# A change to a kernel

A Trainium2 kernel in Tile for eight cores. Each change is traced through the code before it is run; then its result is given, and at the end why.

## The inputs

From the reference program:

~~~python
kernel_name = 'mk_audio_tower_d1_tok_audfeat768_r4_c40f69'
~~~

The reference program's inputs, by name, type and shape, before any split over the cores:

~~~text
x: bfloat16 [64, 256, 192]
L0_tok_Wq: bfloat16 [8, 16]
L0_tok_bq: bfloat16 [8]
L0_tok_Wkv: bfloat16 [16, 16]
L0_tok_bkv: bfloat16 [8]
L0_attn_Wq: bfloat16 [192, 768]
L0_attn_Wk: bfloat16 [192, 192]
L0_attn_Wv: bfloat16 [192, 192]
L0_attn_Wo: bfloat16 [768, 192]
L0_ffn_in_weight: bfloat16 [768, 192]
L0_ffn_in_bias: bfloat16 [768]
L0_ffn_out_weight: bfloat16 [768, 192]
~~~

## The kernel

This version passes the check below.

~~~python
import numpy as np
import ml_dtypes
from concourse import mybir
import concourse.bass as bass
from concourse.libnrt import PhysicalAddress, get_dma_mask_from_physical, logical_to_physical_core_id
BF = mybir.dt.bfloat16
F32 = mybir.dt.float32
A = mybir.AluOpType
AF = mybir.ActivationFunctionType
X = mybir.AxisListType.X
N_LOC, D, T, HID = 8, 192, 128, 768
NH, NKV, HD = 12, 3, 64
ATTN_SCALE = float((HD * 4 / 12) ** (-0.5))
TOK_SCALE = float(1.0 / np.sqrt(np.float32(D)))
HUM = 24
def input_shard_spec():
    return {"x": (("core_a", "core_b", "hbm"), None, None)}
def _tables():
    p = np.arange(128)
    ident = np.eye(128, dtype=np.float32)
    same = (p[:, None] // 8) == (p[None, :] // 8)
    mask = np.where(same, 0.0, -1e30).astype(np.float32)
    bd = ((p[:, None] // 16) == np.arange(8)[None, :]).astype(np.float32)
    inv = 1.0 / (10000.0 ** (np.arange(0, HD, 2, dtype=np.float32) / HD))
    fr = np.outer(np.arange(T, dtype=np.float32), inv.astype(np.float32)).astype(np.float32)
    cos, sin = np.cos(fr), np.sin(fr)
    ck = np.concatenate([cos, cos], 1)
    sk = np.concatenate([sin, -sin], 1)
    cq = np.concatenate([ck, ck], 1).T
    sq = np.concatenate([sk, sk], 1).T
    sel = np.zeros((128, 24), np.float32)
    sel[:24] = np.eye(24)
    oh = (p[:, None] % 8 == np.arange(8)[None, :]).astype(np.float32)
    ones = np.ones((128, 1), np.float32)
    parts = [sel, bd, oh, ones, ident, mask, cq, sq, ck, sk]
    offs, o = [], 0
    for a in parts:
        offs.append((o, o + a.shape[1]))
        o += a.shape[1]
    return np.concatenate(parts, 1).astype(ml_dtypes.bfloat16), offs, offs[5][1]
ORDER = """
vp.0 qk.0 qk.1 qTe.0 ve.0:S vp.1 qTe.1 kTe.0:S qt.0 ve.1:S kTe.1:V hum.3 lt.0 qe.0:V hum.2 lt.1 pT.0 qt.1 qk.2
pT.1 qe.1:V av.0 hum.1 av.1 qTe.2 vp.2 rc.1 rc.0 ve.2:S h.1 kTe.2:S h.0 bn.1 hum.12 lt.2 qt.2 bn.0 vp.3 pT.2
ag.1 qk.3 qe.2:S ag.0 av.2 ln.1 ln.0 qTe.3 hum.1 qk.4 ex.1 ve.3:S rc.2 qTe.4 z.1:P ex.0 kTe.3:S hum.6 qt.3 h.2
qe.3:S kTe.4:V hum.3 lt.3 qt.4 bn.2 z.0:P pT.3 hum.2 lt.4 qe.4:S zt.1 ag.2 av.3 pT.4 vp.4 zTe.1:S rc.3 hum.1
vp.5 ln.2 h.3 ve.4:S zt.0 q.1 bn.3 ex.2 ve.5:S zTe.0:V z.2:V av.4 ag.3 qk.6 qb.1:S rc.4 zt.2 q.0 h.4 qTe.6
ln.3 zTe.2:S qswap.1 bn.4 qk.5 ex.3 qc.1:V kTe.6:S qt.6 q.2 qb.0:S z.3:V qTe.5 qe.6:S zt.3 ag.4 lt.6 qc.0:P
kTe.5:V qb.2:S qswap.0 zTe.3:V lt.5 qt.5 ln.4 q.3 pT.6 qc.2:V ex.4 pT.5 z.4:V av.5 qe.5:V vp.6 qb.3:S qk.7
rc.5 qswap.2 h.5 vp.7 qs.1:P qTe.7 ve.6:S kv.1 bn.5 ve.7:S av.6 kTe.7:V kve.1:S rc.6 ag.5 qc.3:V lt.7 ln.5
qt.7 zt.4 k2.1:P qswap.3 pT.7 h.6 ex.5 qe.7:S qs.0:V av.7 z.5:P kv.0 zTe.4:V rc.7 kv.3 qa.1:V kve.0:S q.4 h.7
k1.1:P kve.3:S bn.6 k1.0:P qs.2:V zt.5 kv.2 qb.4:S kr.1:P zTe.5:V wt.1 qa.2:V kve.2:S kv.5 bn.7 qswap.4 k2.3:P
wte.1:S q.5 k1.3:V ag.7 qs.3:V k2.2:P kve.5:S k2.0:V kt.1 qa.3:V wt.0 ln.7 kr.3:P kte.1:S kv.4 qb.5:V ex.7
wte.0:S s1.1 kr.0:P kt.3 z.7:V e1.1 qswap.5 qa.0:V s0.1 k2.5:P kte.3:S zt.7 ag.6 qc.5:V kt.0 e0.1 k1.2:P s0.3
kte.0:V qs.4:V k1.5:P ln.6 zTe.7:V kve.4:S s0.0 kr.2:P qc.4:V ex.6 e0.3 kr.5:V o0.1 o1.1 k2.4:V z.6:P kv.7
r0.1 qa.4:V e0.0 kt.2 q.7 r1.1 n0.1 qs.5:P kve.7:S kte.2:V n1.1 s1.0 qb.7:S kt.5 k1.7:V k1.4:V ot.1 e1.0
kte.5:V qswap.7 k2.7:P zt.6 qc.7:V s0.2 zTe.6:S ote.1:V s1.2 kr.4:P e0.2 o0.0 qa.5:V o1.0 kv.6 r0.0 kr.7:V
wom.1 e1.2 n0.0 kve.6:S q.6 r1.0 h2e.1 n1.0 k2.6:P o0.2 bn2.1 qb.6:S s0.5 k1.6:P r0.2 ag2.1 n0.2 ot.0 va2.1:P
e0.5 kr.6:P kt.4 qswap.6 qs.7:V kt.7 o1.2 ote.0:V s1.5 kte.4:S rs2.1 s1.3 r1.2 kte.7:S qa.7:V qc.6:P kt.6 e1.3
wom.0 n1.2 e1.5 kte.6:V o0.3 h2e.0 ot.2 r0.3 bn2.0 o1.3 z2.1:P ote.2:S o0.5 n0.3 s0.4 ag2.0 s1.4 r1.3 r0.5
e0.4 va2.0:V o1.5 n1.3 qs.6:P wom.2 r1.5 n0.5 ot.3 e1.4 h2e.2 s0.7 n1.5 ote.3:S z2t.1 rs2.0 bn2.2 s1.7 z2e.1:S
qa.6:V o0.4 z2.0:P e0.7 ot.5 ag2.2 r0.4 wom.3 va2.2:V n0.4 e1.7 rs2.2 ote.5:V o1.4 z2t.0 s1.6 h2e.3 s0.6
z2.2:P z2e.0:V e1.6 bn2.3 o0.7 wom.5 r1.4 e0.6 ag2.3 r0.7 n1.4 va2.3:P f1a.0 rs2.3 h2e.5 n0.7 z2.3:P bn2.5
o0.6 z2t.2 ag2.5 ot.4 r0.6 z2e.2:V va2.5:P f1b.0 n0.6 rs2.5 ote.4:V z2t.3 o1.6 ga.0 o1.7 z2e.3:V z2.5:V wom.4
r1.7 r1.6 n1.7 gb.0 z2t.5 f1b.2 n1.6 z2e.5:S f1a.2 range_flag.0 gb.2 h2e.4 range_sum.0 ot.6 bn2.4 ga.2
range_row.0 f2.0 ag2.4 ote.6:V spread.0 f2.1 va2.4:V oo.0 rs2.4 f2.3 oo.1 z2.4:P f2.2 oo.3 ot.7 oo.2 z2t.4
wom.6 ote.7:V send.0 z2e.4:V wom.7 h2e.6 bn2.6 f1b.4 h2e.7 ag2.6 f1a.4 bn2.7 gb.4 va2.6:P ag2.7 rs2.6 va2.7:V
rs2.7 z2.6:V ga.4 z2t.6 z2.7:V z2e.6:S z2t.7 f2.4 z2e.7:S f2.5 oo.4 f1b.6 oo.5 f1a.6 gb.6 ga.6 f2.6 f2.7 oo.6
oo.7
""".split()
def kernel(tc, ins, outs):
    nc = tc.nc
    V, S, P, PE = nc.vector, nc.scalar, nc.gpsimd, nc.tensor
    x, out = ins["x"], outs[0]
    tab, offs, split = _tables()
    cst = nc.inline_tensor(tab, name="cst_tab")
    from contextlib import ExitStack
    with ExitStack() as es:
        cp = es.enter_context(tc.sbuf_pool(name="const", bufs=1))
        wk = es.enter_context(tc.sbuf_pool(name="work", bufs=2))
        ps = es.enter_context(tc.psum_pool(name="ps", bufs=4))
        pbig = es.enter_context(tc.psum_pool(name="pbig", bufs=2))
        def bank(shape, dt=F32):
            return ps.tile(shape, dt, name="mm", tag="mm")
        wsmall = cp.tile([24, 16], BF, name="wsmall")
        nc.sync.dma_start(out=wsmall[0:8, :], in_=ins["L0_tok_Wq"][:, :])
        nc.scalar.dma_start(out=wsmall[8:24, :], in_=ins["L0_tok_Wkv"][:, :])
        S.preload_act_table_set("natural_log_exp_and_others")
        ct = cp.tile([128, split], BF, name="ct")
        nc.sync.dma_start(out=ct[:], in_=cst[:, 0:split])
        xs = cp.tile([128, N_LOC, 2, D], BF, name="xs")
        def load_x(a, b):
            nc.sync.dma_start(out=xs[:, a:b], in_=x[a:b].rearrange("n (h p) d -> p n h d", h=2))
        load_x(0, 1)
        b_b = cp.tile([128, 2, 8], BF, name="b_b")
        nc.sync.dma_start(out=b_b[:, 0], in_=ins["L0_tok_bq"][None, :].broadcast_to([128, 8]))
        load_x(1, 2)
        nc.sync.dma_start(out=b_b[:, 1], in_=ins["L0_tok_bkv"][None, :].broadcast_to([128, 8]))
        load_x(2, 4)
        load_x(4, 6)
        load_x(6, 8)
        wkv = cp.tile([96, 2, 384], BF, name="wkv")
        nc.sync.dma_start(out=wkv[:, :, 0:192], in_=ins["L0_attn_Wk"][:, :].rearrange("(c p) f -> p c f", c=2))
        nc.sync.dma_start(out=wkv[:, :, 192:384], in_=ins["L0_attn_Wv"][:, :].rearrange("(c p) f -> p c f", c=2))
        wq = cp.tile([96, 2, HID], BF, name="wq")
        nc.sync.dma_start(out=wq[:], in_=ins["L0_attn_Wq"][:, :].rearrange("(c p) f -> p c f", c=2))
        ct2 = cp.tile([128, tab.shape[1] - split], BF, name="ct2")
        nc.sync.dma_start(out=ct2[:], in_=cst[:, split:])
        win = cp.tile([128, 6, D], BF, name="win")
        nc.sync.dma_start(out=win[:], in_=ins["L0_ffn_in_weight"][:, :].rearrange("(p c) f -> p c f", p=128))
        wo = cp.tile([128, 6, D], BF, name="wo")
        nc.sync.dma_start(out=wo[:], in_=ins["L0_attn_Wo"][:, :].rearrange("(p c) f -> p c f", p=128))
        winT = cp.tile([97, 2, HID], BF, name="winT")
        nc.sync.dma_start(out=winT[96:97, 0].rearrange("p (c f) -> p c f", c=6),
                          in_=ins["L0_ffn_in_bias"][None, :].rearrange("o (f c) -> o c f", c=6))
        wout = cp.tile([128, 6, D], BF, name="wout")
        nc.sync.dma_start(out=wout[:], in_=ins["L0_ffn_out_weight"][:, :].rearrange("(p c) f -> p c f", p=128))
        sel, bd, oh, ones, ident, mask = [ct[:, a:b] for a, b in offs[:6]]
        cq, sq, ck, sk = [ct2[:, a - split:b - split] for a, b in offs[6:]]
        zero = cp.tile([128, T], BF, name="zero")
        V.memset(zero[:], 0.0)
        idle = pbig.tile([128, T], F32, name="idle", tag="sc")
        def hum(k):
            for _ in range(k):
                PE.matmul(idle[:], lhsT=zero[:], rhs=zero[:], start=True, stop=True)
        hum(HUM)
        eps = cp.tile([128, 1], F32, name="eps")
        V.memset(eps[:], 1e-5)
        bw_ps = bank([128, 24])
        wrep = cp.tile([24, 8, 16], BF, name="wrep")
        V.tensor_copy(wrep[:], wsmall[:, :][:, None, :].broadcast_to([24, 8, 16]))
        PE.matmul(bw_ps[:], lhsT=wrep[:].rearrange("p b t -> p (b t)"), rhs=sel[0:24, :], start=True, stop=True)
        hum(7)
        bdqk = cp.tile([128, 2, 64], BF, name="bdqk")
        bdv = cp.tile([128, 2, 128], BF, name="bdv")
        V.memset(bdv[:], 0.0)
        bdm = bd[:, :, None].broadcast_to([128, 8, 8])
        for j, dsts in enumerate(((bdqk[:, 0],), (bdqk[:, 1],), (bdv[:, 0, 0:64], bdv[:, 1, 64:128]))):
            for dst in dsts:
                V.scalar_tensor_tensor(dst.rearrange("p (b s) -> p b s", s=8),
                                       bw_ps[:, j * 8:(j + 1) * 8][:, None, :].broadcast_to([128, 8, 8]),
                                       TOK_SCALE if j == 0 else 1.0, bdm, A.mult, A.mult)
        bqs = cp.tile([128, 8, 8], F32, name="bqs")
        V.tensor_scalar(bqs[:], b_b[:, 0][:, None, :].broadcast_to([128, 8, 8]), TOK_SCALE, None, A.mult)
        bvf = cp.tile([128, 1], F32, name="bvf")
        bsel = cp.tile([128, 8], F32, name="bsel")
        h_all = cp.tile([128, N_LOC, D], BF, name="h_all")
        h2 = cp.tile([128, N_LOC, D], BF, name="h2")
        rcp = cp.tile([128, N_LOC, NH + 1], F32, name="rcp")
        kT = cp.tile([128, N_LOC, NKV, T], BF, name="kT")
        kva = cp.tile([128, N_LOC, 2 * NKV, 65], BF, name="kva")
        va = kva[:, :, NKV:]
        P.memset(va[:, :, :, 64:65], 1.0)
        v_all = cp.tile([128, N_LOC, D + 1], BF, name="v_all")
        P.memset(v_all[:, :, D:D + 1], 1.0)
        z2T = cp.tile([97, 2, N_LOC, T], BF, name="z2T")
        o_sb = cp.tile([128, N_LOC, D], BF, name="o_sb")
        P.tensor_tensor(bsel[:], b_b[:, 1], oh, A.mult)
        V.tensor_reduce(bvf[:], bsel[:], X, A.add)
        P.memset(winT[96:97, 1], 0.0)
        P.memset(z2T[96:97], 1.0)
        mhalf = cp.tile([128, 1], F32, name="mhalf")
        P.memset(mhalf[:], -0.5)
        ctx = [dict() for _ in range(N_LOC)]
        ops = {}
        safe_mode = [False]
        def op(cost, deps=(), alloc=None, uses=(), each=range(N_LOC), kind=None, key=None):
            def deco(fn):
                for n in each:
                    nm = lambda d: d if "." in d else f"{d}.{n}"
                    ops[f"{key or fn.__name__}.{n}"] = (cost, [nm(d) for d in deps], alloc, [nm(u) for u in uses], n, kind, fn)
                return fn
            return deco
        def cols(c):
            return {"PE": 0.515 * c}
        def copy(e, dst, src):
            (S.copy if e == "S" else V.tensor_copy)(dst, src)
        def vec(e):
            return V if e == "V" else P
        X_AT = (3700, 4400, 5850, 5850, 6950, 6950, 8050, 8050)
        for n in range(N_LOC):
            ops[f"xin.{n}"] = ({"-": X_AT[n]}, [], None, [], n, None, None)
        for i, (nm, at) in enumerate((("wkv", 8860), ("wq", 9730), ("ct2", 10030), ("win", 10930), ("wo", 11820), ("wout", 13060), ("bq", 4200), ("bv", 4700))):
            ops["in." + nm] = ({"-": at}, [], None, [], 0, None, None)
        @op(cols(512), ["xin"], "mm")
        def qk(n, e):
            t = bank([96, 2, 2, 128])
            for hf in range(2):
                for c in range(2):
                    PE.matmul(t[:, c, hf], lhsT=xs[:, n, hf, c * 96:(c + 1) * 96],
                              rhs=bdqk[:].rearrange("p a b -> p (a b)"), start=True, stop=True)
            ctx[n]["qk"] = t[:].rearrange("p c h f -> p (c h) f")
        @op({"V": 335}, ["qk", "in.bq"], None, ["qk"])
        def qTe(n, e):
            t = wk.tile([96, 2, 128], BF, name="qT", bufs=8)
            V.tensor_tensor(t[:].rearrange("p c (h f) -> p (c h) f", h=2), ctx[n]["qk"][:, :, 0:64],
                            bqs[0:96].rearrange("p b s -> p (b s)")[:, None, :].broadcast_to([96, 4, 64]), A.add)
            ctx[n]["qT"] = t
        @op({"S": 264, "V": 300}, ["qk", "qTe"], None, ["qk"])
        def kTe(n, e):
            t = wk.tile([96, 2, 128], BF, name="kTt", bufs=8)
            copy(e, t[:].rearrange("p c (h f) -> p (c h) f", h=2), ctx[n]["qk"][:, :, 64:128])
            ctx[n]["kTt"] = t
        @op(cols(384), ["xin"], "mm")
        def vp(n, e):
            t = bank([128, D])
            for hf in range(2):
                PE.matmul(t[:], lhsT=bdv[:, hf], rhs=xs[:, n, hf], start=hf == 0, stop=hf == 1)
            ctx[n]["vp"] = t
        @op({"S": 304, "V": 325}, ["vp", "in.bv"], None, ["vp"])
        def ve(n, e):
            if e == "V":
                V.tensor_scalar(v_all[:, n, 0:D], ctx[n]["vp"][:], bvf[:], None, A.add)
            else:
                S.activation(v_all[:, n, 0:D], ctx[n]["vp"][:], AF.Identity, bias=bvf[:])
        @op(cols(192), ["qTe"], "mm")
        def qt(n, e):
            t = bank([128, 2, 96], BF)
            for c in range(2):
                PE.transpose(t[:, c], ctx[n]["qT"][:, c], ident[0:96, 0:96])
            ctx[n]["qt"] = t
        @op({"S": 211, "V": 160}, ["qt"], None, ["qt"])
        def qe(n, e):
            q = wk.tile([128, D], BF, name="q", bufs=8)
            copy(e, q[:], ctx[n]["qt"][:].rearrange("p c d -> p (c d)"))
            ctx[n]["q"] = q
        @op(cols(384), ["qTe", "kTe"], "mm")
        def lt(n, e):
            c_ = ctx[n]
            nmx = None
            if safe_mode[0]:
                L = bank([128, T])
                PE.matmul(L[:], lhsT=ident, rhs=mask, start=True, stop=False)
                for c in range(2):
                    PE.matmul(L[:], lhsT=c_["qT"][:, c], rhs=c_["kTt"][:, c], start=False, stop=c == 1)
                nmx = wk.tile([128, 1], BF, name="nm", bufs=2)
                V.tensor_reduce(nmx[:], L[:], X, A.max, negate=True)
            t = bank([128, T])
            PE.matmul(t[:], lhsT=ident, rhs=mask, start=True, stop=False)
            for c in range(2):
                PE.matmul(t[:], lhsT=c_["kTt"][:, c], rhs=c_["qT"][:, c], start=False,
                          stop=c == 1 and nmx is None)
            if nmx is not None:
                PE.matmul(t[:], lhsT=nmx[:].broadcast_to([128, 128]), rhs=ident, start=False, stop=True)
            c_["lt"] = t
        @op({"S": 158}, ["lt"], None, ["lt"], kind="exp")
        def pT(n, e):
            t = wk.tile([128, T], BF, name="pT", bufs=8)
            S.activation(t[:], ctx[n]["lt"][:], AF.Exp)
            ctx[n]["pT"] = t
        @op(cols(193), ["pT", "ve"], "mm")
        def av(n, e):
            t = bank([128, D + 1])
            PE.matmul(t[:], lhsT=ctx[n]["pT"][:], rhs=v_all[:, n], start=True, stop=True)
            ctx[n]["av"] = t
        @op({"V": 71}, ["av"])
        def rc(n, e):
            V.reciprocal(rcp[:, n, NH:NH + 1], ctx[n]["av"][:, D:D + 1])
        @op({"V": 329}, ["av", "rc", "qe"], None, ["av"])
        def h(n, e):
            V.scalar_tensor_tensor(h_all[:, n], ctx[n]["av"][:, 0:D], rcp[:, n, NH:NH + 1], ctx[n]["q"][:], A.mult, A.add)
        def stats(n, key, src):
            ctx[n][key] = wk.tile([128, 6], F32, name=key, bufs=8)
            V.bn_stats(ctx[n][key][:], src)
        def aggregate(n, key, st):
            ctx[n][key] = wk.tile([128, 2], F32, name=key, bufs=8)
            V.bn_aggr(ctx[n][key][:], ctx[n][st][:])
        @op({"V": 269}, ["h"])
        def bn(n, e):
            stats(n, "st", h_all[:, n])
        @op({"V": 75}, ["bn"])
        def ag(n, e):
            aggregate(n, "mv", "st")
        @op({"S": 188}, ["ag"], kind="exp")
        def ln(n, e):
            ctx[n]["rs"] = wk.tile([128, 1], F32, name="rs", bufs=8)
            S.activation(ctx[n]["rs"][:], ctx[n]["mv"][:, 1:2], AF.Ln, bias=eps[:])
        @op({"S": 94}, ["ln"], kind="exp")
        def ex(n, e):
            S.activation(ctx[n]["rs"][:], ctx[n]["rs"][:], AF.Exp, scale=-0.5)
        @op({"V": 240, "P": 976}, ["ex"])
        def z(n, e):
            t = wk.tile([128, D], BF, name="z", bufs=8)
            vec(e).tensor_scalar(t[:], h_all[:, n], ctx[n]["mv"][:, 0:1], ctx[n]["rs"][:], A.subtract, A.mult)
            ctx[n]["z"] = t
        def transpose2(src):
            tp = bank([96, 2, T], BF)
            for c in range(2):
                PE.transpose(tp[:, c], src[:, c * 96:(c + 1) * 96], ident)
            return tp
        @op(cols(256), ["z"], "mm")
        def zt(n, e):
            ctx[n]["zt"] = transpose2(ctx[n]["z"])
        @op({"V": 198, "S": 264}, ["zt"], None, ["zt"])
        def zTe(n, e):
            t = wk.tile([96, 2, T], BF, name="zT", bufs=8)
            copy(e, t[:], ctx[n]["zt"][:])
            ctx[n]["zT"] = t
        @op(cols(768), ["zTe", "in.wkv"], "mm")
        def kv(n, e):
            t = bank([128, 384])
            for c in range(2):
                PE.matmul(t[:], lhsT=ctx[n]["zT"][:, c], rhs=wkv[:, c], start=c == 0, stop=c == 1)
            ctx[n]["kv"] = t
        @op({"S": 371, "V": 470}, ["kv"], None, ["kv"])
        def kve(n, e):
            copy(e, kva[:, n, :, 0:64], ctx[n]["kv"][:].rearrange("p (g d) -> p g d", g=2 * NKV))
        @op(cols(1536), ["zTe", "in.wq"], "sc")
        def q(n, e):
            t = pbig.tile([128, 6, T], F32, name="qp", tag="sc")
            for c in range(6):
                for cc in range(2):
                    PE.matmul(t[:, c], lhsT=wq[:, cc, c * 128:(c + 1) * 128], rhs=ctx[n]["zT"][:, cc],
                              start=cc == 0, stop=cc == 1)
            ctx[n]["qp"] = t
        @op({"S": 691, "V": 865}, ["q"], None, ["q"])
        def qb(n, e):
            t = wk.tile([128, 6, T], BF, name="qb", bufs=8)
            copy(e, t[:], ctx[n]["qp"][:])
            ctx[n]["qb"] = t
        @op({"P": 504, "V": 168}, ["kve", "in.ct2"])
        def k1(n, e):
            t = wk.tile([128, NKV, HD], BF, name="k1", bufs=8)
            vec(e).tensor_tensor(t[:], kva[:, n, 0:NKV, 0:64], ck[:, None, :].broadcast_to([128, NKV, HD]), A.mult)
            ctx[n]["k1"] = t
        @op({"P": 646, "V": 230}, ["kve", "in.ct2"])
        def k2(n, e):
            t = wk.tile([128, NKV, HD], BF, name="k2", bufs=8)
            for a in range(2):
                b = 1 - a
                vec(e).tensor_tensor(t[:, :, a * 32:(a + 1) * 32], kva[:, n, 0:NKV, b * 32:(b + 1) * 32],
                                sk[:, None, a * 32:(a + 1) * 32].broadcast_to([128, NKV, 32]), A.mult)
            ctx[n]["k2"] = t
        @op({"P": 810, "V": 269}, ["k1", "k2"])
        def kr(n, e):
            t = wk.tile([128, NKV, 2, HD], BF, name="kr", bufs=8)
            vec(e).tensor_tensor(t[:], ctx[n]["k1"][:, :, None, :].broadcast_to([128, NKV, 2, HD]),
                            ctx[n]["k2"][:, :, None, :].broadcast_to([128, NKV, 2, HD]), A.add)
            ctx[n]["kr"] = t
        @op(cols(384), ["kr"], "mm")
        def kt(n, e):
            t = bank([128, NKV, T], BF)
            for kvh in range(NKV):
                PE.transpose(t[:, kvh], ctx[n]["kr"][:, kvh].rearrange("p c d -> p (c d)"), ident)
            ctx[n]["kt"] = t
        @op({"V": 265, "S": 371}, ["kt"], None, ["kt"])
        def kte(n, e):
            copy(e, kT[:, n], ctx[n]["kt"][:])
        @op({"SP": 1800}, ["qb"])
        def qswap(n, e):
            t = wk.tile([128, 6, T], BF, name="qsw", bufs=8)
            for a in range(4):
                b = a ^ 1
                nc.sync.dma_start(out=t[a * 32:(a + 1) * 32], in_=ctx[n]["qb"][b * 32:(b + 1) * 32])
            ctx[n]["qsw"] = t
        @op({"-": 2000}, ["qswap"])
        def qland(n, e):
            pass
        @op({"V": 469, "P": 1590}, ["qb", "in.ct2"])
        def qc(n, e):
            t = wk.tile([128, 6, T], BF, name="qr", bufs=8)
            vec(e).tensor_tensor(t[:], ctx[n]["qb"][:], cq[:, None, :].broadcast_to([128, 6, T]), A.mult)
            ctx[n]["qr"] = t
        @op({"V": 469, "P": 1590}, ["qland"])
        def qs(n, e):
            t = ctx[n]["qsw"]
            vec(e).tensor_tensor(t[:], t[:], sq[:, None, :].broadcast_to([128, 6, T]), A.mult)
        @op({"V": 469, "P": 1590}, ["qc", "qs"])
        def qa(n, e):
            t = ctx[n]["qr"]
            vec(e).tensor_tensor(t[:], t[:], ctx[n]["qsw"][:], A.add)
        def exp_scores(dst, src):
            S.activation(dst, src, AF.Exp, scale=ATTN_SCALE)
        def score_mm(dst, n, kvh, last):
            for par in range(2):
                r = slice(par * 64, par * 64 + 64)
                PE.matmul(dst[:, par], lhsT=kT[r, n, kvh],
                          rhs=ctx[n]["qr"][r, 2 * kvh:2 * kvh + 2].rearrange("p j t -> p (j t)"), start=True, stop=last)
        def probs(n, part):
            kvs = ((0, 1), (2,))[part]
            if not safe_mode[0]:
                sp = pbig.tile([128, 2, 2, 2 * T], F32, name="sc", tag="sc")
                for u, kvh in enumerate(kvs):
                    score_mm(sp[:, :, u], n, kvh, True)
                ctx[n][f"sp{part}"] = sp
                return
            pe_t = wk.tile([128, 2, len(kvs), 2, T], BF, name=f"pe_t{part}", bufs=8)
            for u, kvh in enumerate(kvs):
                nmh = wk.tile([128, 2, 2], BF, name="nmh")
                mp = pbig.tile([128, 2, 512], F32, name="sc_m", tag="sc")
                for j in range(2):
                    for par in range(2):
                        r = slice(par * 64, par * 64 + 64)
                        PE.matmul(mp[:, par, j * T:(j + 1) * T], lhsT=ctx[n]["qr"][r, 2 * kvh + j],
                                  rhs=kT[r, n, kvh], start=True, stop=True)
                V.tensor_reduce(nmh[:], mp[:, :, 0:2 * T].rearrange("p a (j k) -> p a j k", j=2), X, A.max, negate=True)
                sp = pbig.tile([128, 2, 512], F32, name="sc_s", tag="sc")
                score_mm(sp[:, :, 0:2 * T], n, kvh, False)
                for par in range(2):
                    for j in range(2):
                        PE.matmul(sp[:, par, j * T:(j + 1) * T],
                                  lhsT=nmh[:, par, j:j + 1].broadcast_to([128, 128]), rhs=ident,
                                  start=False, stop=j == 1)
                exp_scores(pe_t[:, :, u].rearrange("p a j k -> p a (j k)"), sp[:, :, 0:2 * T])
            ctx[n][f"pe{part}"] = pe_t
        def exps(n, part):
            if safe_mode[0]:
                return
            k = 2 - part
            pe_t = wk.tile([128, 2, k, 2, T], BF, name=f"pe_t{part}", bufs=8)
            exp_scores(pe_t[:].rearrange("p a u j k -> p a u (j k)"), ctx[n][f"sp{part}"][:, :, 0:k])
            ctx[n][f"pe{part}"] = pe_t
        @op(cols(512), ["kte", "qa"], "sc", kind="half")
        def s0(n, e):
            probs(n, 0)
        @op({"S": 904}, ["s0"], None, ["s0"], kind="exp")
        def e0(n, e):
            exps(n, 0)
        @op(cols(256), ["kte", "qa"], "sc", kind="half")
        def s1(n, e):
            probs(n, 1)
        @op({"S": 478}, ["s1"], None, ["s1"], kind="exp")
        def e1(n, e):
            exps(n, 1)
        def heads_out(n, hh):
            t = bank([128, 6, 65])
            for k in range(6):
                hd = hh * 6 + k
                kvh, j, par = hd // 4, (hd % 4) // 2, hd % 2
                PE.matmul(t[:, k], lhsT=ctx[n][f"pe{kvh // 2}"][:, par, kvh % 2, j], rhs=va[:, n, kvh],
                          start=True, stop=True)
            ctx[n][f"op{hh}"] = t
        def reciprocals(n, hh):
            if hh == 0:
                ctx[n]["osb"] = wk.tile([128, NH, HD], BF, name="osb", bufs=8)
            V.reciprocal(rcp[:, n, hh * 6:hh * 6 + 6], ctx[n][f"op{hh}"][:, :, 64])
        def normalize(n, hh):
            hs = slice(hh * 6, hh * 6 + 6)
            V.tensor_tensor(ctx[n]["osb"][:, hs], ctx[n][f"op{hh}"][:, :, 0:64],
                            rcp[:, n, hs][:, :, None].broadcast_to([128, 6, 64]), A.mult)
        @op(cols(390), ["e0", "e1"], "mm")
        def o0(n, e):
            heads_out(n, 0)
        @op({"V": 102}, ["o0"])
        def r0(n, e):
            reciprocals(n, 0)
        @op({"V": 469}, ["o0", "r0"], None, ["o0"])
        def n0(n, e):
            normalize(n, 0)
        @op(cols(390), ["e0", "e1"], "mm")
        def o1(n, e):
            heads_out(n, 1)
        @op({"V": 102}, ["o1", "r0"])
        def r1(n, e):
            reciprocals(n, 1)
        @op({"V": 469}, ["o1", "r1", "n0"], None, ["o1"])
        def n1(n, e):
            normalize(n, 1)
        @op(cols(768), ["n1"], "mm")
        def ot(n, e):
            t = bank([128, 6, T], BF)
            of = ctx[n]["osb"][:].rearrange("p a d -> p (a d)").rearrange("p (m c) -> p c m", c=6)
            for c in range(6):
                PE.transpose(t[:, c], of[:, c], ident)
            ctx[n]["otp"] = t
        @op({"S": 691, "V": 465}, ["ot"], None, ["ot"])
        def ote(n, e):
            t = wk.tile([128, 6, T], BF, name="ot", bufs=8)
            copy(e, t[:], ctx[n]["otp"][:])
            ctx[n]["ot"] = t
        @op(cols(1152), ["ote", "in.wo"], "mm")
        def wom(n, e):
            t = bank([128, D])
            for c in range(6):
                PE.matmul(t[:], lhsT=ctx[n]["ot"][:, c], rhs=wo[:, c], start=c == 0, stop=c == 5)
            ctx[n]["wp"] = t
        @op({"V": 270}, ["wom"], None, ["wom"])
        def h2e(n, e):
            V.tensor_tensor(h2[:, n], h_all[:, n], ctx[n]["wp"][:], A.add)
        @op({"V": 269}, ["h2e"])
        def bn2(n, e):
            stats(n, "st2", h2[:, n])
        @op({"V": 75}, ["bn2"])
        def ag2(n, e):
            aggregate(n, "mv2", "st2")
        @op({"P": 175, "V": 70}, ["ag2"])
        def va2(n, e):
            ctx[n]["rs2"] = wk.tile([128, 1], F32, name="rs2", bufs=8)
            vec(e).tensor_scalar(ctx[n]["rs2"][:], ctx[n]["mv2"][:, 1:2], 1e-5, None, A.add)
        @op({"P": 505}, ["va2"])
        def rs2(n, e):
            P.tensor_tensor(ctx[n]["rs2"][:], ctx[n]["rs2"][:], mhalf[:], A.pow)
        @op({"V": 240, "P": 976}, ["rs2"])
        def z2(n, e):
            t = wk.tile([128, D], BF, name="z2", bufs=8)
            vec(e).tensor_scalar(t[:], h2[:, n], ctx[n]["mv2"][:, 0:1], ctx[n]["rs2"][:], A.subtract, A.mult)
            ctx[n]["z2"] = t
        @op(cols(256), ["z2"], "mm")
        def z2t(n, e):
            ctx[n]["z2t"] = transpose2(ctx[n]["z2"])
        @op({"V": 198, "S": 264}, ["z2t"], None, ["z2t"])
        def z2e(n, e):
            copy(e, z2T[0:96, :, n], ctx[n]["z2t"][:])
        def win_t(half, e):
            t = bank([96, 6, 128], BF)
            for c in range(6):
                PE.transpose(t[:, c], win[:, c, half * 96:(half + 1) * 96], ident)
            ctx[half]["wint"] = t
        def win_e(half, e):
            copy(e, winT[0:96, half], ctx[half]["wint"][:].rearrange("p c f -> p (c f)"))
        op(cols(768), ["in.win"], "mm", each=range(2), key="wt")(win_t)
        op({"V": 465, "S": 691}, ["wt"], None, ["wt"], each=range(2), key="wte")(win_e)
        def hidden(n0, part):
            c0, cn = ((0, 4), (4, 2))[part]
            t = pbig.tile([128, cn, 2 * T], F32, name="hp", tag="sc")
            for k in range(cn):
                c = c0 + k
                for cc in range(2):
                    PE.matmul(t[:, k], lhsT=winT[:, cc, c * 128:(c + 1) * 128], rhs=z2T[:, cc, n0:n0 + 2],
                              start=cc == 0, stop=cc == 1)
            ctx[n0][f"hp{part}"] = t
        def gelus(n0, part):
            c0, cn = ((0, 4), (4, 2))[part]
            if ctx[n0].setdefault("gelus", 0) % 2 == 0:
                ctx[n0]["hs"] = wk.tile([128, 6, 2, T], BF, name="hs", bufs=4)
            ctx[n0]["gelus"] += 1
            hs = ctx[n0]["hs"]
            S.activation(hs[:, c0:c0 + cn].rearrange("p c n t -> p c (n t)"), ctx[n0][f"hp{part}"][:], AF.Gelu)
        for p in range(0, N_LOC, 2):
            ready = [f"z2e.{p}", f"z2e.{p + 1}", "wte.0", "wte.1"]
            op(cols(2048), ready, "sc", each=[p], key="f1a")(lambda n, e: hidden(n, 0))
            op(cols(1024), ready, "sc", each=[p], key="f1b")(lambda n, e: hidden(n, 1))
            op({"S": 904}, ["f1a"], None, ["f1a"], each=[p], kind="gelu", key="ga")(lambda n, e: gelus(n, 0))
            op({"S": 478}, ["f1b"], None, ["f1b"], each=[p], kind="gelu", key="gb")(lambda n, e: gelus(n, 1))
            @op(cols(1152), [f"ga.{p}", f"gb.{p}", "in.wout"], "mm", each=(p, p + 1))
            def f2(n, e):
                t = bank([128, D])
                for c in range(6):
                    PE.matmul(t[:], lhsT=ctx[n - n % 2]["hs"][:, c, n % 2], rhs=wout[:, c], start=c == 0, stop=c == 5)
                ctx[n]["fp"] = t
            @op({"V": 270}, ["f2"], None, ["f2"], each=(p, p + 1))
            def oo(n, e):
                V.tensor_tensor(o_sb[:, n], h2[:, n], ctx[n]["fp"][:], A.add)
        op({"PE": 0}, each=range(1, 64), key="hum")(lambda n, e: hum(n))
        flag_row = cp.tile([1, 32], BF, name="flag_row")
        flag_all = cp.tile([1, 8, 32], BF, name="flag_all")
        @op({"V": 600}, [f"{r}.{n}" for r in ("r0", "r1", "rc") for n in range(N_LOC)], each=[0])
        def range_flag(_, e):
            r = rcp[:].rearrange("p n h -> p (n h)")
            ext = wk.tile([128, 2], F32, name="ext")
            bad = wk.tile([128, 1], BF, name="bad")
            V.tensor_reduce(ext[:, 0:1], r, X, A.max)
            V.tensor_reduce(ext[:, 1:2], r, X, A.min)
            V.tensor_scalar(ext[:, 1:2], ext[:, 1:2], 1e-30, None, A.is_lt)
            V.scalar_tensor_tensor(bad[:], ext[:, 0:1], 1e20, ext[:, 1:2], A.is_gt, A.max)
            ctx[0]["bad"] = bad
        @op(cols(60), ["range_flag"], "mm", each=[0])
        def range_sum(_, e):
            t = bank([128, 1])
            PE.matmul(t[:], lhsT=ctx[0]["bad"][:].broadcast_to([128, 128]), rhs=ones, start=True, stop=True)
            ctx[0]["bads"] = t
        @op({"V": 70}, ["range_sum"], None, ["range_sum"], each=[0])
        def range_row(_, e):
            V.tensor_copy(flag_row[:], ctx[0]["bads"][0:1, :].broadcast_to([1, 32]))
        def any_flag():
            worst = wk.tile([1, 1], F32, name="worst")
            V.tensor_reduce(worst[:], flag_all[:].rearrange("p r f -> p (r f)"), X, A.max)
            fl = cp.tile([1, 1], mybir.dt.int32, name="fl")
            V.tensor_copy(fl[:], worst[:])
            return nc.values_load(fl[0:1, 0:1], min_val=0, max_val=128)
        dr = es.enter_context(tc.tile_pool(name="dram", bufs=1, space=bass.MemoryType.DRAM))
        gath = dr.tile([8, N_LOC, T, D], BF, name="gath", addr_space="Local")
        ov = out[:, :, :].rearrange("(r n) p f -> r n (p f)", r=8)
        EARLY, LATE = ((0, 2), (2, 4)), ((4, 6), (6, 7), (7, 8))
        EVERY = [list(range(8))]
        def gather(cc, sems, pieces):
            for arm in tc.SwitchCoreId([mybir.EngineType.Pool, mybir.EngineType.SP], n=256):
                rank, node = arm.logical % 8, arm.node_id_4
                phys = [logical_to_physical_core_id(arm.logical - rank + r, node, trn_type="TRN2") for r in range(8)]
                masks = [get_dma_mask_from_physical(p, phys[0]) for p in phys]
                if rank:
                    pa = PhysicalAddress.from_phys(phys[0], node_id=node)
                    for sem, (a, b) in zip(sems, pieces):
                        cc.remote_dma(gath[rank, a:b].rearrange("n p f -> p n f"), o_sb[:, a:b],
                                      remote_sem=sem, pid=pa.pnc, routing_id=pa.rid, dma_engine_mask=masks[rank])
                else:
                    cc.wait_entry_barrier(synchronizes=[gath[:, a:b] for a, b in pieces])
                    for sem, (a, b) in zip(sems, pieces):
                        nc.sync.dma_start(out=out[a:b].rearrange("n p f -> p n f"), in_=o_sb[:, a:b])
                        cc.wait_inc(sem, sum(bin(m).count("1") for m in masks[1:]), acquire=[gath[:, a:b]])
                        nc.sync.dma_start(out=ov[1:8, a:b], in_=gath[1:8, a:b].rearrange("r n p f -> r n (p f)"))
        @op({"P": 500}, [f"oo.{n}" for n in range(4)] + [f"qswap.{n}" for n in range(N_LOC)], each=[0])
        def send(_, e):
            gather(cc, cc.sems[0:2], EARLY)
        @op({"P": 100}, ["range_row"], each=[0])
        def spread(_, e):
            cc.remote_dma_broadcast_einops(flag_all[:], flag_row[:], remote_sem=cc.sems[5], repeat="R p f -> S p R f")
        def emit(entry):
            k, _, e = entry.partition(":")
            ops[k][6](ops[k][4], e)
        with tc.collective(replica_groups=EVERY, sems=6, shared_outs=[gath[:], flag_all[:]]) as cc:
            with tc.manual_schedule():
                for entry in ORDER:
                    emit(entry)
            cc.wait_inc(cc.sems[5], 16, acquire=[flag_all[:]])
            gather(cc, cc.sems[2:5], LATE)
        flag = any_flag()
        with tc.If(flag != 0):
            safe_mode[0] = True
            ffn = ("f1a", "f1b", "f2", "ga", "gb", "oo")
            skip = ffn + ("wt", "wte", "range_flag", "range_sum", "range_row", "spread", "send", "hum")
            for n in range(N_LOC):
                for entry in ORDER:
                    name, _, k = entry.split(":")[0].partition(".")
                    if int(k) == n and name not in skip:
                        emit(entry)
            for entry in ORDER:
                if entry.split(".")[0] in ffn:
                    emit(entry)
            with tc.collective(replica_groups=EVERY, sems=5, shared_outs=[gath[:]]) as cc:
                gather(cc, cc.sems, EARLY + LATE)
~~~

## The check

Each version is built for the chip and then run in the instruction-level simulator with its race detector on. The run must end, and the outputs must be finite and agree with the reference within bounds. A version can fail by a data race, a semaphore race, a deadlock, NaN or inf, wrong values, a read of memory that it has not written, or a refusal by the build. The simulator fills memory that was never written with NaN and refuses most reads of bytes that still belong to an earlier tile. Tile gives a tile its slot at its first write; tiles of one tag take their slots in the order in which the code first writes them, while other ready work may be reordered; a deadlock over slots is found when the kernel is built.

## Change 1, to the kernel above

~~~diff
--- before.py
+++ after.py
@@ -345,14 +345,14 @@
         @op({"V": 265, "S": 371}, ["kt"], None, ["kt"])
         def kte(n, e):
             copy(e, kT[:, n], ctx[n]["kt"][:])
-        @op({"SP": 1800}, ["qb"])
+        @op({"SP": 1150}, ["qb"])
         def qswap(n, e):
             t = wk.tile([128, 6, T], BF, name="qsw", bufs=8)
-            for a in range(4):
-                b = a ^ 1
-                nc.sync.dma_start(out=t[a * 32:(a + 1) * 32], in_=ctx[n]["qb"][b * 32:(b + 1) * 32])
+            to, fr = [u[:].rearrange("(g s p) c t -> s g p (c t)", s=2, p=32) for u in (t, ctx[n]["qb"])]
+            for a in range(2):
+                nc.sync.dma_start(out=to[a], in_=fr[1 - a])
             ctx[n]["qsw"] = t
-        @op({"-": 2000}, ["qswap"])
+        @op({"-": 1800}, ["qswap"])
         def qland(n, e):
             pass
         @op({"V": 469, "P": 1590}, ["qb", "in.ct2"])
~~~

### Trace

1. The diff, hunk by hunk.
- `@op({"SP": 1800}` becomes `{"SP": 1150}`: the cost entry of `qswap` in `ops`.
- The body of `qswap`: four DMAs on slices `t[a * 32:(a + 1) * 32]` become two DMAs on rearranged views. They write tile `qsw` and read tile `qb`, both pool `wk`, `[128, 6, T]` bf16, `bufs=8`, issued from `nc.sync`.
- `{"-": 2000}` becomes `{"-": 1800}`: the cost entry of `qland`.

2. The costs. `emit` runs `ops[k][6](ops[k][4], e)`, which uses only the function and `n`. Entry 0, the cost, is never read in the printed code, and `ORDER` is unchanged. `qland` has the body `pass` and is absent from `ORDER`. Neither number reaches an instruction.

3. Space and slots. `wk.tile([128, 6, T], BF, name="qsw", bufs=8)` is untouched: 6 × 128 × 2 = 1536 bytes per partition per slot. No PSUM bank or new tag appears. The first write of `qsw` is still inside `qswap.n`, in the order 1, 0, 2, 3, 4, 5, 7, 6: eight tiles, eight slots.

4. The intended mapping. Old code: quadrant a receives quadrant `a ^ 1`, so 0←1, 1←0, 2←3, 3←2. The new split `(g s p)` with s=2, p=32 gives g=2 and partition = 64g + 32s + p. `to[0]` names partitions 0–31 and 64–95, `fr[1]` names 32–63 and 96–127. `to[1]` names 32–63 and 96–127, `fr[0]` names 0–31 and 64–95. Read as flat indices, the permutation equals the old one and covers all 128 partitions once.

5. The access patterns in numbers. A row is 768 elements. `(c t)` merges, since c steps 128 and t counts 128. After `[a]`, each view has the shape `g p (c t)` = [2, 32, 768], as [step, count]:
- dim 0 (g): [64 × 768 = 49152, 2]
- dim 1 (p): [768, 32]
- dim 2: [1, 768]

The start is partition 0 for s=0 and partition 32 for s=1. Dims 1 and 2 are contiguous only in the flat reading. Dim 0 cannot fold with dim 1, because 32 × 768 = 24576 is not 49152.

6. Is that operand legal for a DMA on the SBUF side? Dim 0 steps 64 partitions, and dim 1, a non-leading dim, steps one whole partition. The Trainium skill, page "DMA: Bandwidth & Descriptors", states that the descriptor generator takes the partition from dim 0 only and applies later steps inside that partition's row, so such a pattern lands in unrelated SBUF bytes. It names one exemption, a destination walked through a shape register. Nothing in `nc.sync.dma_start(out=to[a], in_=fr[1 - a])` uses one, and the source has the same form. Both operands break the rule. The old slices had the partition in dim 0 with a step of one row.

7. What the chip would move on the first trip, `qswap.1`, a=0. It reads partitions 32 and 96, a run of 32 × 1536 = 49152 bytes from the start of `qb`, whose row holds 1536. It writes partitions 0 and 64 over the same length. For a=1 it reads partitions 0 and 64 and writes 32 and 96. Each run passes the end of its tile by 47616 bytes. Only four partitions of `qsw` receive data. A middle trip, `qswap.4`, and the last, `qswap.6`, differ only in the slot.

8. The readers. `qb.1:S` writes all of `qb` through `copy(e, t[:], ctx[n]["qp"][:])` before `qswap.1`, so the intended source bytes exist. `qs.1:P` then reads `t[:]` on 128 partitions, of which 124 are unwritten under the reading of step 7. `qa` carries that into `qr` and the scores.

9. Where is it met first? The operand is static and is formed while `ORDER` is emitted, at `qswap.1`, before any simulation. The same skill page says the vendor compiler rejects only the plain transposed form and that other forms build and mis-address. The source of `rearrange` and `dma_start` is not printed, so its checks are not known here. If the pattern is lowered as written, the first effect is the read beyond `qb` in step 7.

10. Waits and neighbours. The removed loop held no explicit wait or increment; Tile derives them from the accesses. Neighbours on the SP queue are the weight loads and, later, the DMAs of `send.0`, which touch `out`, `o_sb` and `gath`. The `tc.If` branch re-emits `qswap` with the same views.

11. Weighing. The fault is certain on every schedule: an SBUF operand whose partitions come from two dims. A refusal of that operand at build comes earliest. An out-of-bounds or unwritten read in the run ranks second, NaN third. A pass needs both builder and simulator to take the flat reading of step 4. The forecast is a refusal at the first `dma_start` of `qswap.1`.

Verdict before the run: the build refuses it (chance of passing: 14 in 100).

### Result

The version read memory that it had not written, or went out of bounds.

~~~text
concourse.bass_interp.WorkerFailure: Worker process crashed during simulation: 1 (exit code 1), 2 (exit code 1), 3 (exit code 1), 4 (exit code 1), 5 (exit code 1), 6 (exit code 1), 7 (exit code 1), 8 (exit code 1)
Worker 1 raised ValueError: qb_445: access pattern [[49152, 2], [1, 24576]] at element offset 24576, with 2-byte elements, spans bytes [0, 49152) of each partition, counted from the tensor's first byte there, but the tensor's bytes there are [0, 1536). On trn2 a run past the end does not wrap into the next partition: it lands on whatever is allocated after the tensor in the same one. Keep the access inside the tensor, or allocate one tensor that covers the whole range
(The other workers' errors are in this exception's `raised`, and on stderr.)
~~~

## Why change 1 failed

Another version passed the same check. Against the failing version:

~~~diff
--- before.py
+++ after.py
@@ -345,14 +345,14 @@
         @op({"V": 265, "S": 371}, ["kt"], None, ["kt"])
         def kte(n, e):
             copy(e, kT[:, n], ctx[n]["kt"][:])
-        @op({"SP": 1150}, ["qb"])
+        @op({"SP": 1800}, ["qb"])
         def qswap(n, e):
             t = wk.tile([128, 6, T], BF, name="qsw", bufs=8)
-            to, fr = [u[:].rearrange("(g s p) c t -> s g p (c t)", s=2, p=32) for u in (t, ctx[n]["qb"])]
-            for a in range(2):
-                nc.sync.dma_start(out=to[a], in_=fr[1 - a])
+            for a in range(4):
+                b = a ^ 1
+                nc.sync.dma_start(out=t[a * 32:(a + 1) * 32], in_=ctx[n]["qb"][b * 32:(b + 1) * 32])
             ctx[n]["qsw"] = t
-        @op({"-": 1800}, ["qswap"])
+        @op({"-": 2000}, ["qswap"])
         def qland(n, e):
             pass
         @op({"V": 469, "P": 1590}, ["qb", "in.ct2"])
@@ -551,7 +551,7 @@
             V.tensor_reduce(ext[:, 0:1], r, X, A.max)
             V.tensor_reduce(ext[:, 1:2], r, X, A.min)
             V.tensor_scalar(ext[:, 1:2], ext[:, 1:2], 1e-30, None, A.is_lt)
-            V.scalar_tensor_tensor(bad[:], ext[:, 0:1], 1e20, ext[:, 1:2], A.is_gt, A.max)
+            V.scalar_tensor_tensor(bad[:], ext[:, 0:1], -1.0, ext[:, 1:2], A.is_gt, A.max)
             ctx[0]["bad"] = bad
         @op(cols(60), ["range_flag"], "mm", each=[0])
         def range_sum(_, e):
~~~

The fault is in `rearrange("(g s p) c t -> s g p (c t)", s=2, p=32)`, applied to the SBUF tiles `t` and `ctx[n]["qb"]`. A row holds 6 × 128 = 768 elements. After indexing s, g is dim 0 with step 64 × 768 = 49152 and count 2. The p dim (step 768, count 32) folds with the row into one run of 32 × 768 = 24576 elements.

That is the printed `[[49152, 2], [1, 24576]]`. Offset 24576 is partition 32, so this is the source `fr[1]` at a=0, likely in `qswap.1`. The run covers 49152 bytes where the tile has 1536.

The deciding rule is in the message and in the Trainium skill, "DMA: Bandwidth & Descriptors". The partition comes from dim 0 only. A run past the tensor's end builds, runs and stays in the same partition.

The destination `to[a]` has the same shape and overruns `qsw`, though the message does not report it.

The repair restores four DMAs on `t[a * 32:(a + 1) * 32]` and `[b * 32:(b + 1) * 32]`. There dim 0 steps one row and each run is 1536 bytes. This cures both sides. The passing version also changes the threshold in `range_flag` from `1e20` to `-1.0`; that line bears on whether the `tc.If` branch runs and touches no operand of `qswap`. The kernel printed at the top keeps `1e20`, has the same four DMAs and passes too. A chip would be harmed: it would read foreign bytes and overwrite whatever follows `qsw` (not run).

The trace in hindsight. Steps 5 to 7 reached the cause, and their numbers recount correctly: 49152 bytes against 1536, an overrun of 47616. The error is the ranking in step 11: "A refusal of that operand at build comes earliest." It assumed a builder check that no printed line shows.

Step 9 held the evidence against it: "other forms build and mis-address", and "the first effect is the read beyond `qb`". The skill page cited there says such patterns build and run, so the supported forecast was the out-of-bounds access that step 11 ranked second.

Step 5 noted that dims 1 and 2 are contiguous in the flat reading but did not fold them; step 7 did use the folded length of 49152 bytes. Folded to `[1, 24576]`, no later dim visibly steps a partition. The operand is then a plain run past the end of the row.

The destination overrun of step 7 and the unwritten `qsw` partitions of step 8 come from the same views. The passing version has neither.

To carry over. When a change merges partition-sliced DMAs through a rearranged SBUF view, write out the [step, count] pairs, fold contiguous dims, and compare the bytes of the later dims with the tile's row. If the partitions are split over two dims and the later dims fold, on both sides of the DMA, into one run of the same length that is longer than the row, as here, expect an out-of-bounds access in the run rather than a refusal at build.
